# Per-group start of the input row statistics on the Vector engine, and unrolled last tile pairs on the Tensor engine with the final degree fold placed earlier

A Trainium2 kernel in raw Bass, reviewed for correctness before it was run.

## The reference

~~~python
import numpy as np
import jax
import jax.numpy as jnp
def _softmax(x, axis=-1):
    return jax.nn.softmax(x, axis=axis)
def _gelu(x):
    return jax.nn.gelu(x, approximate=True)
def _silu(x):
    return jax.nn.silu(x)
def _sigmoid(x):
    return jax.nn.sigmoid(x)
def _layernorm(x, axis=-1, eps=1e-05):
    m = jnp.mean(x, axis=axis, keepdims=True)
    v = jnp.var(x, axis=axis, keepdims=True)
    return (x - m) / jnp.sqrt(v + eps)
def _scatter_add(tgt, idx, src, axis=0):
    return tgt.at[idx].add(src)
def _segment_sum(src, seg, n):
    return jax.ops.segment_sum(src, seg, n)
kernel_name = 'mk_gps_d1_gnn_r8_fda3bc'
def setup_inputs(seed: int=0):
    np.random.seed(seed)
    _w = jnp.asarray
    def _rec_inputs():
        import jax
        import jax.numpy as jnp
        _gk = jax.random.key(seed)
        x = -0.000124 + 1 * jax.random.normal(jax.random.fold_in(_gk, 1), (6250, 256), jnp.float32)
        src = jax.random.randint(jax.random.fold_in(_gk, 2), (200000,), 0, 6250, jnp.int32)
        dst = jax.random.randint(jax.random.fold_in(_gk, 3), (200000,), 0, 6250, jnp.int32)
        _o = jnp.argsort(dst, stable=True)
        src = src[_o]
        dst = dst[_o]
        edge_weight = jax.random.uniform(jax.random.fold_in(_gk, 12), (200000,), jnp.float32, 0.0, 0.999999)
        return (x, src, dst, edge_weight)
    x, src, dst, edge_weight = _rec_inputs()
    def _L0_gnn_setup():
        import jax, jax.numpy as jnp
        import numpy as np
        N_NODES = 18870
        N_EDGES = 150000
        DIM = 256
        EPS = 1e-05
        def _layer_norm(x, g, b):
            mu = jnp.mean(x, axis=-1, keepdims=True)
            var = jnp.mean(jnp.square(x - mu), axis=-1, keepdims=True)
            return (x - mu) * jax.lax.rsqrt(var + EPS) * g + b
        def _gcn_conv(x, edge_index, edge_weight, W, b):
            n = x.shape[0]
            row, col = (edge_index[0], edge_index[1])
            loop = jnp.arange(n, dtype=row.dtype)
            row = jnp.concatenate([row, loop])
            col = jnp.concatenate([col, loop])
            ew = jnp.concatenate([edge_weight, jnp.ones((n,), dtype=x.dtype)])
            deg = jax.ops.segment_sum(ew, col, num_segments=n)
            dis = jnp.where(deg > 0, jax.lax.rsqrt(jnp.where(deg > 0, deg, 1.0)), 0.0)
            norm = dis[row] * ew * dis[col]
            h = x @ W.T
            msg = h[row] * norm[:, None]
            out = jax.ops.segment_sum(msg, col, num_segments=n)
            return out + b
        def _block(x, edge_index, edge_weight, g, bln, W, b):
            h = _layer_norm(x, g, bln)
            h = _gcn_conv(h, edge_index, edge_weight, W, b)
            h = jax.nn.relu(h)
            return x + h
        key = jax.random.key(seed)
        ks = jax.random.split(key, 8)
        s = 0.05
        return {'x': jax.random.normal(ks[0], (N_NODES, DIM), dtype=jnp.float32), 'edge_index': jax.random.randint(ks[1], (2, N_EDGES), 0, N_NODES, dtype=jnp.int64) if jax.config.jax_enable_x64 else jax.random.randint(ks[1], (2, N_EDGES), 0, N_NODES).astype(jnp.int32), 'edge_weight': jax.random.uniform(ks[2], (N_EDGES,), dtype=jnp.float32), 'ln6_g': jnp.ones((DIM,), jnp.float32), 'ln6_b': jnp.zeros((DIM,), jnp.float32), 'W6': jax.random.normal(ks[3], (DIM, DIM), jnp.float32) * s, 'b6': jnp.zeros((DIM,), jnp.float32), 'ln7_g': jnp.ones((DIM,), jnp.float32), 'ln7_b': jnp.zeros((DIM,), jnp.float32), 'W7': jax.random.normal(ks[4], (DIM, DIM), jnp.float32) * s, 'b7': jnp.zeros((DIM,), jnp.float32), 'Wp': jax.random.normal(ks[5], (DIM, DIM), jnp.float32) * s, 'bp': jnp.zeros((DIM,), jnp.float32)}
    _L0_gnn_all = _L0_gnn_setup()
    _L0_gnn_in = {k: v for k, v in _L0_gnn_all.items() if k in ('ln6_g', 'ln6_b', 'W6', 'b6', 'ln7_g', 'ln7_b', 'W7', 'b7', 'Wp', 'bp')}
    del _L0_gnn_all
    def _L0_mix_setup():
        import jax, jax.numpy as jnp
        import numpy as np
        NHEAD = 8
        ATT_EPS = 1e-06
        LN_EPS = 1e-05
        def _layernorm(x, g, b):
            mu = jnp.mean(x, axis=-1, keepdims=True)
            var = jnp.mean(jnp.square(x - mu), axis=-1, keepdims=True)
            return (x - mu) * jax.lax.rsqrt(var + LN_EPS) * g + b
        key = jax.random.key(seed)
        ks = jax.random.split(key, 7)
        N, L, C = (4, 2048, 256)
        s = 1.0 / np.sqrt(C)
        return {'x': jax.random.normal(ks[0], (N, L, C), jnp.float32), 'Wq': jax.random.normal(ks[1], (C, C), jnp.float32) * s, 'Wk': jax.random.normal(ks[2], (C, C), jnp.float32) * s, 'Wv': jax.random.normal(ks[3], (C, C), jnp.float32) * s, 'Wm': jax.random.normal(ks[4], (C, C), jnp.float32) * s, 'W1': jax.random.normal(ks[5], (2 * C, 2 * C), jnp.float32) * (1.0 / np.sqrt(2 * C)), 'W2': jax.random.normal(ks[6], (2 * C, C), jnp.float32) * (1.0 / np.sqrt(2 * C)), 'g1': jnp.ones((C,), jnp.float32), 'b1': jnp.zeros((C,), jnp.float32), 'g2': jnp.ones((C,), jnp.float32), 'b2': jnp.zeros((C,), jnp.float32)}
    _L0_mix_all = _L0_mix_setup()
    _L0_mix_in = {k: v for k, v in _L0_mix_all.items() if k in ('Wq', 'Wk', 'Wv', 'Wm', 'W1', 'W2', 'g1', 'b1', 'g2', 'b2')}
    del _L0_mix_all
    def _L0_ffn_setup():
        import jax, jax.numpy as jnp
        import numpy as np
        B, S, D, E, H, K = (4, 512, 256, 8, 512, 2)
        key = jax.random.key(seed)
        ks = jax.random.split(key, 6)
        x = jax.random.normal(ks[0], (B, S, D), jnp.float32)
        Wg = jax.random.normal(ks[1], (D, E), jnp.float32) * 0.02
        bg = jnp.zeros((E,), jnp.float32)
        W1 = jax.random.normal(ks[2], (E, D, H), jnp.float32) * 0.02
        b1 = jnp.zeros((E, H), jnp.float32)
        W2 = jax.random.normal(ks[3], (E, H, D), jnp.float32) * 0.02
        b2 = jnp.zeros((E, D), jnp.float32)
        return {'x': x, 'Wg': Wg, 'bg': bg, 'W1': W1, 'b1': b1, 'W2': W2, 'b2': b2}
    _L0_ffn_all = _L0_ffn_setup()
    _L0_ffn_in = {k: v for k, v in _L0_ffn_all.items() if k in ('Wg', 'bg', 'W1', 'b1', 'W2', 'b2')}
    del _L0_ffn_all
    return {'x': x, 'src': src, 'dst': dst, 'edge_weight': edge_weight, 'L0_gnn_ln6_g': _L0_gnn_in['ln6_g'], 'L0_gnn_ln6_b': _L0_gnn_in['ln6_b'], 'L0_gnn_W6': _L0_gnn_in['W6'], 'L0_gnn_b6': _L0_gnn_in['b6'], 'L0_gnn_ln7_g': _L0_gnn_in['ln7_g'], 'L0_gnn_ln7_b': _L0_gnn_in['ln7_b'], 'L0_gnn_W7': _L0_gnn_in['W7'], 'L0_gnn_b7': _L0_gnn_in['b7'], 'L0_gnn_Wp': _L0_gnn_in['Wp'], 'L0_gnn_bp': _L0_gnn_in['bp'], 'L0_mix_Wq': _L0_mix_in['Wq'], 'L0_mix_Wk': _L0_mix_in['Wk'], 'L0_mix_Wv': _L0_mix_in['Wv'], 'L0_mix_Wm': _L0_mix_in['Wm'], 'L0_mix_W1': _L0_mix_in['W1'], 'L0_mix_W2': _L0_mix_in['W2'], 'L0_mix_g1': _L0_mix_in['g1'], 'L0_mix_b1': _L0_mix_in['b1'], 'L0_mix_g2': _L0_mix_in['g2'], 'L0_mix_b2': _L0_mix_in['b2'], 'L0_ffn_Wg': _L0_ffn_in['Wg'], 'L0_ffn_bg': _L0_ffn_in['bg'], 'L0_ffn_W1': _L0_ffn_in['W1'], 'L0_ffn_b1': _L0_ffn_in['b1'], 'L0_ffn_W2': _L0_ffn_in['W2'], 'L0_ffn_b2': _L0_ffn_in['b2']}
def reference(x, src, dst, edge_weight, L0_gnn_ln6_g, L0_gnn_ln6_b, L0_gnn_W6, L0_gnn_b6, L0_gnn_ln7_g, L0_gnn_ln7_b, L0_gnn_W7, L0_gnn_b7, L0_gnn_Wp, L0_gnn_bp, L0_mix_Wq, L0_mix_Wk, L0_mix_Wv, L0_mix_Wm, L0_mix_W1, L0_mix_W2, L0_mix_g1, L0_mix_b1, L0_mix_g2, L0_mix_b2, L0_ffn_Wg, L0_ffn_bg, L0_ffn_W1, L0_ffn_b1, L0_ffn_W2, L0_ffn_b2):
    import jax
    import jax.numpy as jnp
    def _L0_gnn_ref(x, edge_index, edge_weight, ln6_g, ln6_b, W6, b6, ln7_g, ln7_b, W7, b7, Wp, bp):
        import jax, jax.numpy as jnp
        import numpy as np
        N_NODES = 18870
        N_EDGES = 150000
        DIM = 256
        EPS = 1e-05
        def _layer_norm(x, g, b):
            mu = jnp.mean(x, axis=-1, keepdims=True)
            var = jnp.mean(jnp.square(x - mu), axis=-1, keepdims=True)
            return (x - mu) * jax.lax.rsqrt(var + EPS) * g + b
        def _gcn_conv(x, edge_index, edge_weight, W, b):
            n = x.shape[0]
            row, col = (edge_index[0], edge_index[1])
            loop = jnp.arange(n, dtype=row.dtype)
            row = jnp.concatenate([row, loop])
            col = jnp.concatenate([col, loop])
            ew = jnp.concatenate([edge_weight, jnp.ones((n,), dtype=x.dtype)])
            deg = jax.ops.segment_sum(ew, col, num_segments=n)
            dis = jnp.where(deg > 0, jax.lax.rsqrt(jnp.where(deg > 0, deg, 1.0)), 0.0)
            norm = dis[row] * ew * dis[col]
            h = x @ W.T
            msg = h[row] * norm[:, None]
            out = jax.ops.segment_sum(msg, col, num_segments=n)
            return out + b
        def _block(x, edge_index, edge_weight, g, bln, W, b):
            h = _layer_norm(x, g, bln)
            h = _gcn_conv(h, edge_index, edge_weight, W, b)
            h = jax.nn.relu(h)
            return x + h
        x = _block(x, edge_index, edge_weight, ln6_g, ln6_b, W6, b6)
        x = _block(x, edge_index, edge_weight, ln7_g, ln7_b, W7, b7)
        return x @ Wp.T + bp
    def _L0_mix_ref(x, Wq, Wk, Wv, Wm, W1, W2, g1, b1, g2, b2):
        import jax, jax.numpy as jnp
        import numpy as np
        NHEAD = 8
        ATT_EPS = 1e-06
        LN_EPS = 1e-05
        def _layernorm(x, g, b):
            mu = jnp.mean(x, axis=-1, keepdims=True)
            var = jnp.mean(jnp.square(x - mu), axis=-1, keepdims=True)
            return (x - mu) * jax.lax.rsqrt(var + LN_EPS) * g + b
        N, L, C = x.shape
        H = NHEAD
        D = C // H
        q = (x @ Wq).reshape(N, L, H, D)
        k = (x @ Wk).reshape(N, L, H, D)
        v = (x @ Wv).reshape(N, L, H, D)
        Q = jax.nn.elu(q) + 1.0
        K = jax.nn.elu(k) + 1.0
        v = v / L
        KV = jnp.einsum('nshd,nshv->nhdv', K, v)
        Z = 1.0 / (jnp.einsum('nlhd,nhd->nlh', Q, K.sum(axis=1)) + ATT_EPS)
        msg = jnp.einsum('nlhd,nhdv,nlh->nlhv', Q, KV, Z) * L
        msg = msg.reshape(N, L, C) @ Wm
        msg = _layernorm(msg, g1, b1)
        h = jnp.concatenate([x, msg], axis=-1) @ W1
        h = jax.nn.relu(h) @ W2
        msg = _layernorm(h, g2, b2)
        return x + msg
    def _L0_ffn_ref(x, Wg, bg, W1, b1, W2, b2):
        import jax, jax.numpy as jnp
        import numpy as np
        B, S, D, E, H, K = (4, 512, 256, 8, 512, 2)
        Bv, Sv, Dv = x.shape
        gate_scores = x @ Wg + bg
        _, idx = jax.lax.top_k(gate_scores, K)
        mask = jax.nn.one_hot(idx, E, dtype=x.dtype).sum(axis=-2)
        xf = x.reshape(-1, Dv)
        mf = mask.reshape(-1, E)
        h = jax.nn.gelu(jnp.einsum('td,edh->teh', xf, W1) + b1[None], approximate=False)
        y = jnp.einsum('teh,ehd->ted', h, W2) + b2[None]
        out = jnp.einsum('ted,te->td', y, mf)
        return out.reshape(Bv, Sv, Dv)
    edge_index = jnp.stack([src, dst])
    xn = _layernorm(x, axis=-1)
    x = x + _L0_gnn_ref(xn, edge_index, edge_weight, L0_gnn_ln6_g, L0_gnn_ln6_b, L0_gnn_W6, L0_gnn_b6, L0_gnn_ln7_g, L0_gnn_ln7_b, L0_gnn_W7, L0_gnn_b7, L0_gnn_Wp, L0_gnn_bp) + _L0_mix_ref(xn[None], L0_mix_Wq, L0_mix_Wk, L0_mix_Wv, L0_mix_Wm, L0_mix_W1, L0_mix_W2, L0_mix_g1, L0_mix_b1, L0_mix_g2, L0_mix_b2)[0]
    x = x + _L0_ffn_ref(_layernorm(x, axis=-1)[None], L0_ffn_Wg, L0_ffn_bg, L0_ffn_W1, L0_ffn_b1, L0_ffn_W2, L0_ffn_b2)[0]
    return x
_drawn_inputs = setup_inputs
def setup_inputs(seed=0):
    import zlib
    import numpy as np
    out = dict(_drawn_inputs(seed))
    spreads = {'L0_gnn_ln6_g': (1.0, 0.6),
     'L0_gnn_ln6_b': (0.0, 0.32),
     'L0_gnn_b6': (0.0, 0.314),
     'L0_gnn_ln7_g': (1.0, 0.6),
     'L0_gnn_ln7_b': (0.0, 0.38),
     'L0_gnn_b7': (0.0, 0.321),
     'L0_gnn_bp': (0.0, 0.1),
     'L0_mix_g1': (1.0, 0.2),
     'L0_mix_b1': (0.0, 0.1),
     'L0_mix_g2': (1.0, 0.2),
     'L0_mix_b2': (0.0, 0.1),
     'L0_ffn_bg': (0.0, 0.1),
     'L0_ffn_b1': (0.0, 0.548),
     'L0_ffn_b2': (0.0, 0.1)}
    factors = {}
    for name, (base, spread) in spreads.items():
        noise = np.random.default_rng([zlib.crc32(name.encode()), seed]).standard_normal(out[name].shape)
        drawn = base * np.exp(spread * noise) if base else spread * noise
        out[name] = jnp.asarray(drawn.astype(out[name].dtype))
    for name, factor in factors.items():
        out[name] = (out[name] * factor).astype(out[name].dtype)
    return out
~~~

## The kernel before

This version passed the check below.

Parts that the change does not touch are left out, as marked.

~~~python
from contextlib import ExitStack
import numpy as np
import concourse.bass as bass
from concourse import mybir
ALU = mybir.AluOpType
ACT = mybir.ActivationFunctionType
AX = mybir.AxisListType
F32 = mybir.dt.float32
I32 = mybir.dt.int32
BF16 = mybir.dt.bfloat16
F16 = mybir.dt.float16
P = 128
N_NODES, N_EDGES, D = 6250, 200000, 256
KB = D // P
W = -(-N_NODES // P)
NCH = -(-N_EDGES // P)
U = 4
PIECES = 8
STATIC = U * PIECES
OWN = STATIC - 1
SLOTS = OWN
S_SLOTS = 16
EARLY = (8, 16)
LO_MIN = 1
DEG = OWN + 5
PACK = 4
FRONT = 8
NCOL = -(-(NCH + 1) // 8) * 8
NO_EDGES = NCH
RB = -(-NCH // P)
REST_FROM = NCOL + FRONT
DCOL = NCOL + FRONT
EDGE_LINKS = 6
HEADS, HD = 8, 32
HPB = P // HD
NE, HID = 8, 512
HBLK = HID // P
EW_COLS = NE * (KB * HID + HBLK * D)
EW_STEP = -(-EW_COLS // W // 8) * 8
Z_UP, W_UP, H_UP = 1024.0, 1024.0, 256.0
HALVES = ((0, 0), (0, 1), (1, 0))
EPS = 1e-5
ATT_EPS = 1e-6
Q, QN = 4, P // 4
PARTS = 3
XG = 7
CUTS = (0, 4 * XG, 6 * XG, W)
H_DVE = CUTS[2]
RSQRT_BITS = 0x5F3759DF
NEWTON = 3
LN_LINKS = 5 + 3 * NEWTON
L1_LINKS = 2 * LN_LINKS + 6
WEIGHT_LOADS = 20
N_CONSTS = 27
# ... lines 55 to 62 left out
def gps_kernel(nc, x, src_cols, dst_cols, ew_cols, dst_rows, vecs, W6T, W7T, WpT, Wq, Wk, Wv, Wm, W1, W2,
               ln_cols, mix_cols, Wg, bg, eW, eb1, eb2, out):
    with ExitStack() as ctx:
        def sb(name, shape, dt=F32):
            return ctx.enter_context(nc.sbuf_tensor(name, shape, dt))
        sems = {}
        class Sems:
            def __getitem__(self, name):
                if name not in sems:
                    sems[name] = ctx.enter_context(nc.semaphore(name))
# ... lines 73 to 75 left out
        xn_d = nc.dram_tensor("xn_d", [(W + 1) * P, D], F32).ap()
        h1_d = nc.dram_tensor("h1_d", [(W + 2) * P, D], F32).ap()
        h2_d = nc.dram_tensor("h2_d", [(W + 2) * P, D], F32).ap()
        x1_d = nc.dram_tensor("x1_d", [(W + 1) * P, D], F32).ap()
        r_d = nc.dram_tensor("r_d", [(W + 1) * P, D], F32).ap()
# ... lines 81 to 137 left out
        bank = [ctx.enter_context(nc.psum_tensor(f"bank{i}", [P, 512], F32)) for i in range(8)]
# ... lines 139 to 194 left out
        TABLES = 12
# ... lines 196 to 210 left out
        def _(sp):
# ... lines 212 to 214 left out
            for i in range(0, W, XG):
                sp.dma_start(xh[:, i:i + XG, :],
                             x[i * P:(i + XG) * P, :].rearrange("(t p) d -> p t d", p=P)).then_inc(s["x_in"], 16)
            n = 0
            for t, a in ((w6, W6T), (w7, W7T), (wp, WpT), (wq, Wq), (wk, Wk), (wv, Wv), (wm, Wm), (w1, W1), (w2, W2)):
# ... lines 220 to 240 left out
            def h1_rows(g):
                sp.dma_start(h1_d[(g * XG + 1) * P:((g + 1) * XG + 1) * P, :].rearrange("(t p) d -> p t d", p=P),
                             xh[:, g * XG:(g + 1) * XG, :]).then_inc(s["h1_out"], 16)
            tile(0, 0)
            with sp.Fori(0, CUTS[2] // 2) as p:
                tile(2 * p + 1, 1)
                tile(2 * p + 2, 0)
            for g in range(2):
                sp.wait_ge(s["h_act"], (g + 1) * XG)
                h1_rows(g)
            with sp.Fori(CUTS[2] // 2, (W - 1) // 2) as p:
                tile(2 * p + 1, 1)
                tile(2 * p + 2, 0)
            for g in range(2, H_DVE // XG):
                sp.wait_ge(s["h_act"], (g + 1) * XG)
                h1_rows(g)
            for t, n in ((H_DVE, 4), (H_DVE + 4, XG - 4)):
                sp.wait_ge(s["h_dve"], t + n - H_DVE)
                sp.dma_start(h1_d[(t + 1) * P:(t + n + 1) * P, :].rearrange("(t p) d -> p t d", p=P),
                             xh[:, t:t + n, :]).then_inc(s["h1_out"], 16)
            sp.wait_ge(s["blank_out"], 16 * 6)
            sp.wait_ge(s["kv_acc"], W)
            sp.wait_ge(s["h1_out"], 16 * (W // XG + 1))
            for b in range(2):
                sp.wait_ge(s[f"xn_out{b}"], 16 * ((W + 1 - b) // 2))
# ... lines 266 to 320 left out
        def _(pool):
# ... lines 322 to 410 left out
            def root_end(i):
                v, _, y, _ = root(i)
                pc.link(pool.tensor_scalar(v, v, 0.0, None, ALU.is_gt))
                pool.tensor_tensor(dis[:, 1 + CUTS[i]:1 + CUTS[i + 1]], y, v, ALU.mult).then_inc(s["dis_set"], 1)
            assert NEWTON == 3
            pool.wait_ge(s["tab_set"], TABLES)
# ... lines 417 to 465 left out
        def _(act):
            act.wait_ge(s["consts"], N_CONSTS)
            def xn_tile(t, b, p):
                act.wait_ge(s[f"xn_out{b}"], 16 * p)
                if not isinstance(t, int):
                    act.wait_ge(s["kv_acc"], t - 1)
                act.activation(t_b[b][:, :], xh[:, bass.ds(t, 1), :], ACT.Identity, scale=rstd_all[:, bass.ds(t, 1)],
                               bias=shift_all[:, bass.ds(t, 1)]).then_inc(s["xn_done"], 1)
            def turned(t):
# ... lines 475 to 483 left out
            def scaled(t):
                act.activation(xh[:, bass.ds(t, 1), :], xh[:, bass.ds(t, 1), :], ACT.Copy,
                               scale=dis[:, bass.ds(t + 1, 1)]).then_inc(s["h_act"], 1)
            def degrees_out(i):
                act.wait_ge(s["deg_fold"], i + 1)
                act.copy(deg_w[:, CUTS[i]:CUTS[i + 1]], bank[2][:, 0:CUTS[i + 1] - CUTS[i]]).then_inc(s["deg_out"], 1)
            def pair(p, scale=None, out=None):
                for b in (0, 1):
                    t = 2 * p + b
                    key_exp(t)
                    if scale is not None:
                        scaled(scale + 2 * b)
                    turned(t + 1)
                    if b == 0 and out is not None:
                        degrees_out(out)
                    if not isinstance(t, int):
                        xn_tile(t + 2, b, p + 1)
                    elif t + 2 < W:
                        act.wait_ge(s["kv_acc"], t + 1)
                        xn_tile(t + 2, b, p + 1)
                    if scale is not None:
                        scaled(scale + 2 * b + 1)
            act.wait_ge(s["shift_ps"], 3)
# ... lines 507 to 519 left out
            turned(0)
            first, second = CUTS[1] // 2, CUTS[2] // 2
            with act.Fori(0, first) as p:
                pair(p)
            pair(first, out=0)
            pair(first + 1)
            act.wait_ge(s["dis_set"], 1)
            with act.Fori(first + 2, second) as p:
                pair(p, scale=4 * p - 4 * (first + 2))
            n = 4 * (second - first - 2)
            pair(second, scale=n, out=1)
            pair(second + 1, scale=n + 4)
            assert n + 8 == CUTS[1]
            act.wait_ge(s["dis_set"], 2)
            pair(second + 2, scale=n + 8)
            degrees_out(2)
            key_exp(W - 1)
            with act.Fori(n + 12, H_DVE) as t:
                scaled(t)
            act.wait_ge(s["kv_acc"], W)
# ... lines 540 to 544 left out
            def next_h_scaled(w):
                act.wait_ge(s["h7_ps"], w + 1)
                act.wait_ge(s["h2_out"], 16 * w)
                act.activation(u4[:, :], wide(7), ACT.Copy, scale=dis[:, bass.ds(w, 1)]).then_inc(s["h2_done"], 1)
            with act.Fori(0, W) as w:
                act.wait_ge(s["xn1_tp"], w + 1)
                act.wait_ge(s["hh_ps"], w)
# ... lines 552 to 575 left out
            def window2(w, epilogue=True):
# ... lines 577 to 583 left out
                for e in range(NE):
                    if epilogue and e == 3:
                        act.wait_ge(s["z3_tp"], w + 1)
                        act.wait_ge(s["zc_set"], w + 1)
                        act.copy(zT[:, :, :], half(1)).then_inc(s["zn_set"], 1)
                    if epilogue and e == 5:
                        act.wait_ge(s["mt_ps"], w + 1)
                        act.wait_ge(s["b2_ps"], w)
# ... lines 592 to 598 left out
                    act.activation(hT_part[e % 2][0][:, :, :], hT[e % 2][:, :, :], ACT.Copy,
                                   scale=H_UP).then_inc(s["h_high"], 1)
            with act.Fori(0, W) as w:
                window2(w)
            window2(W)
            window2(W + 1, epilogue=False)
        def inv_sqrt(dve, ch, v, minus_half, y, t):
            dve.tensor_scalar(minus_half, v, -0.5, None, ALU.mult)
            ch.link(dve.tensor_scalar(y.bitcast(I32), v.bitcast(I32), 1, None, ALU.arith_shift_right))
            ch.link(dve.tensor_scalar(y.bitcast(I32), y.bitcast(I32), -1.0, float(RSQRT_BITS), ALU.mult, ALU.add))
            for _ in range(NEWTON):
                ch.link(dve.tensor_tensor(t, y, y, ALU.mult))
                ch.link(dve.tensor_tensor(t, t, minus_half, ALU.mult))
                ch.link(dve.scalar_tensor_tensor(out=y, in0=t, scalar=1.5, in1=y, op0=ALU.add, op1=ALU.mult))
        def layer_norm(dve, ch, *tiles):
            n = len(tiles)
            for i, (xin, _) in enumerate(tiles):
                last = dve.bn_stats(st[:, 6 * i:6 * i + 6], xin)
            ch.link(last)
            dve.sem_inc(s["gate"], 1)
            for i in range(n):
                last = dve.bn_aggr(mv[:, 2 * i:2 * i + 2], st[:, 6 * i:6 * i + 6])
            ch.link(last)
            var, minus_half, rs, tmp = (rstd[:, i * n:(i + 1) * n] for i in range(4))
            ch.link(dve.tensor_scalar(var, mv[:, 0:2 * n].rearrange("p (i a) -> p i a", a=2)[:, :, 1], EPS, None, ALU.add))
            inv_sqrt(dve, ch, var, minus_half, rs, tmp)
            return [dve.tensor_scalar(xout, xin, mv[:, 2 * i:2 * i + 1], rs[:, i:i + 1], ALU.subtract, ALU.mult)
                    for i, (xin, xout) in enumerate(tiles)]
        @block.vector
        def _(dve):
            ch = Chain(dve, s["dve_links"], 0, 0, 0)
            dve.wait_ge(s["rows_in"], 16)
            ch.link(dve.tensor_copy(drow_f, drow_i))
            dve.tensor_reduce(cmin, drow_f, AX.X, ALU.min)
            ch.link(dve.tensor_reduce(cmax, drow_f, AX.X, ALU.max))
            dve.wait_ge(s["consts"], N_CONSTS)
            wins = win_first[:, 0:W].unsqueeze(2).to_broadcast([P, W, RB])
            ch.link(dve.tensor_scalar(cmin, cmin, float(1 - P), None, ALU.add))
            dve.tensor_tensor(touch[0], wins, cmin.unsqueeze(1).to_broadcast([P, W, RB]), ALU.is_ge)
            ch.link(dve.tensor_tensor(touch[1], wins, cmax.unsqueeze(1).to_broadcast([P, W, RB]), ALU.is_le))
            ch.link(dve.tensor_tensor(touch[0], touch[0], touch[1], ALU.mult))
            ids = chunk_id[:, :].unsqueeze(1).to_broadcast([P, W, RB])
            ch.link(dve.tensor_tensor(touch[1], touch[0], ids, ALU.mult))
            ch.link(dve.tensor_tensor(touch[2], touch[1], touch[0], ALU.add))
            dve.tensor_reduce(range_part[:, W:2 * W], touch[2], AX.X, ALU.max).then_inc(s["prep_set"], 1)
            ch.link(dve.tensor_scalar(touch[0], touch[0], float(NCH), None, ALU.mult))
            ch.link(dve.tensor_tensor(touch[0], touch[0], touch[1], ALU.subtract))
            dve.tensor_reduce(range_part[:, 0:W], touch[0], AX.X, ALU.max).then_inc(s["prep_set"], 1)
            dve.tensor_reduce(pick, ident[:, :].rearrange("p (n c) -> p c n", c=PACK), AX.X, ALU.add)
            for q in range(Q):
                dve.tensor_reduce(fold[:, q, q * QN:(q + 1) * QN], ident[:, :].rearrange("p (n c) -> p n c", c=PACK), AX.X,
                                  ALU.add).then_inc(s["prep_set"], 1)
            dve.wait_ge(s["edges_in"], 16 * 3)
            dve.tensor_scalar(ints_q, dst_i, QN.bit_length() - 1, None, ALU.arith_shift_right).then_inc(s["prep_set"], 1)
            dve.tensor_scalar(ints_n, dst_i, QN - 1, None, ALU.bitwise_and).then_inc(s["prep_set"], 1)
            dve.wait_ge(s["x_in"], 16 * (W // XG))
            with dve.Fori(0, W // XG) as g:
                for i in range(XG):
                    dve.bn_stats(st_all[:, bass.ds(g * XG + i, 1), :].rearrange("p a b -> p (a b)"),
                                 xh[:, bass.ds(g * XG + i, 1), :].rearrange("p a b -> p (a b)")).then_inc(s["bn_all"], 1)
            dve.wait_ge(s["range_max"], 1)
            def row(i):
                return rg[:, i, :]
            first, last, prev, lo, eq, gap, shared, n_all, n_deg = (row(i) for i in range(9))
            ch.link(dve.tensor_scalar(first, range_all[0:1, 0:W], -1.0, float(NCH), ALU.mult, ALU.add))
            dve.tensor_scalar(last, range_all[0:1, W:2 * W], -1.0, None, ALU.add)
            dve.memset(rg[:, 2, 0:1], -1.0)
            ch.link(dve.tensor_scalar(rg[:, 2, 1:W], range_all[0:1, W:2 * W - 1], -1.0, None, ALU.add))
            ch.link(dve.tensor_scalar(lo, last, float(1 - OWN), float(LO_MIN), ALU.add, ALU.max))
            dve.tensor_tensor(eq, first, prev, ALU.is_equal)
            ch.link(dve.tensor_tensor(gap, lo, prev, ALU.subtract))
            ch.link(dve.scalar_tensor_tensor(out=eq, in0=prev, scalar=float(LO_MIN + OWN - 1), in1=eq, op0=ALU.is_ge,
                                             op1=ALU.mult))
            ch.link(dve.scalar_tensor_tensor(out=shared, in0=gap, scalar=2.0, in1=eq, op0=ALU.is_ge, op1=ALU.mult))
            ch.link(dve.tensor_tensor(n_deg, lo, first, ALU.subtract))
            ch.link(dve.tensor_tensor(n_all, n_deg, shared, ALU.subtract))
            ch.link(dve.tensor_scalar(n_all, n_all, 1.0, None, ALU.max))
            ch.link(dve.tensor_scalar(n_deg, n_deg, float(OWN - DEG), 1.0, ALU.add, ALU.max))
            step, a, b = 1, 7, 9
            while step < W:
                dve.tensor_copy(rg[:, b:b + 2, 0:step], rg[:, a:a + 2, 0:step])
                ch.link(dve.tensor_tensor(rg[:, b:b + 2, step:W], rg[:, a:a + 2, step:W], rg[:, a:a + 2, 0:W - step], ALU.add))
                a, b, step = b, (11 if b == 9 else 9), 2 * step
            total = rg[:, a, W - 1:W]
            base, base_deg, spare, spare2 = row(13), row(14), row(15), row(4)
            dve.tensor_tensor(base, row(a), n_all, ALU.subtract)
            ch.link(dve.tensor_tensor(base_deg, row(a + 1), n_deg, ALU.subtract))
            t_set = s["tab_set"]
            dve.tensor_copy(tab[:, T_LO, W:W + 1], lo[:, 0:1])
            dve.tensor_copy(tab[:, T_LO, 0:W], lo).then_inc(t_set, 1)
            dve.memset(tab[:, T_SHARED, W:W + 1], NO_EDGES)
            dve.tensor_copy(tab[:, T_N, 0:W], n_all).then_inc(t_set, 1)
            dve.tensor_copy(tab[:, T_DN, 0:W], n_deg).then_inc(t_set, 1)
            dve.tensor_copy(tab[:, T_BASE, 0:W], base).then_inc(t_set, 1)
            dve.tensor_scalar(tab[:, T_BASE2, 0:W], base, total, None, ALU.add).then_inc(t_set, 1)
            dve.tensor_copy(tab[:, T_DBASE, 0:W], base_deg).then_inc(t_set, 1)
            ch.link(dve.scalar_tensor_tensor(out=spare, in0=prev, scalar=float(-NO_EDGES), in1=shared, op0=ALU.add,
                                             op1=ALU.mult))
            dve.tensor_scalar(tab[:, T_SHARED, 0:W], spare, float(NO_EDGES), None, ALU.add).then_inc(t_set, 1)
            ch.link(dve.tensor_tensor(gap, lo, n_all, ALU.subtract))
            dve.tensor_scalar(tab[:, T_REST, 0:W], gap, 1.0, None, ALU.add).then_inc(t_set, 1)
            ch.link(dve.scalar_tensor_tensor(out=gap, in0=base, scalar=float(REST_FROM), in1=gap, op0=ALU.add,
                                             op1=ALU.subtract))
            dve.tensor_copy(tab[:, T_OFF, 0:W], gap).then_inc(t_set, 1)
            dve.tensor_scalar(tab[:, T_OFF2, 0:W], gap, total, None, ALU.add).then_inc(t_set, 1)
# ... lines 704 to 706 left out
            dve.scalar_tensor_tensor(out=tab[:, T_DOFF, 0:W], in0=base_deg, scalar=float(REST_FROM), in1=spare2,
                                     op0=ALU.add, op1=ALU.subtract).then_inc(t_set, 1)
            dve.wait_ge(s["bn_all"], W)
            def stat(i):
                return st_all[:, :, i]
            dve.tensor_tensor(w_s1[:, :], stat(1), stat(4), ALU.subtract)
            dve.tensor_tensor(w_s2[:, :], stat(2), stat(5), ALU.add)
# ... lines 714 to 732 left out
            def degrees(t, b):
                lo = own_column(dve, t)
                cols = bass.ds(lo + (OWN - DEG + FRONT), DEG)
                if not isinstance(t, int):
                    dve.wait_ge(s["deg_ps"], t - 1)
                dve.tensor_tensor(oh_q, dst_q[:, cols].unsqueeze(1).to_broadcast([P, Q, DEG]),
# ... lines 739 to 762 left out
            def rows_h(t):
                dve.wait_ge(s["h_ps"], t + 1)
                dve.scalar_tensor_tensor(out=xh[:, bass.ds(t, 1), :].rearrange("p a b -> p (a b)"), in0=wide(7),
                                         scalar=rstd2_all[:, bass.ds(t, 1)], in1=u8[:, :], op0=ALU.mult,
                                         op1=ALU.add).then_inc(s["h_set"], 1)
# ... lines 768 to 771 left out
            degrees_sum(0, 0)
            with dve.Fori(0, (W - 1) // 2) as p:
                for b in (1, 0):
                    t = 2 * p + (1 - b)
# ... lines 776 to 779 left out
                    degrees_sum(t + 1, b)
            last_w = slice(CUTS[2], W)
            dve.wait_ge(s["deg_out"], len(CUTS) - 1)
            deg, y, mh, tmp = (v[:, last_w] for v in (deg_w, w_s1, w_s2, w_s3))
            ch.link(dve.tensor_scalar(deg, deg, 1.0, None, ALU.add))
            ch.link(dve.tensor_scalar(dis[:, 1 + CUTS[2]:], deg, 0.0, None, ALU.is_gt))
            ch.link(dve.tensor_scalar(deg, deg, float(np.finfo(np.float32).tiny), None, ALU.max))
            inv_sqrt(dve, ch, deg, mh, y, tmp)
            dve.tensor_tensor(dis[:, 1 + CUTS[2]:], dis[:, 1 + CUTS[2]:], y, ALU.mult).then_inc(s["dis_set"], 1)
            keys(W - 1)
            rows_h(W - 1)
            dve.wait_ge(s["dis_set"], len(CUTS) - 1)
            dve.wait_ge(s["h_set"], W)
            for t in range(H_DVE, W):
                dve.tensor_scalar(xh[:, t, :], xh[:, t, :], dis[:, t + 1:t + 2], None, ALU.mult).then_inc(s["h_dve"], 1)
            dve.wait_ge(s["kv_acc"], W)
            dve.tensor_copy(u5[:, :], wide(5)).then_inc(s["kxT_set"], 1)
            dve.wait_ge(s["deg_fold"], len(CUTS))
            for k in range(KB):
                dve.tensor_tensor(kvx[:, k, 0:P].rearrange("p (h d) -> p h d", h=HPB),
                                  half(3)[:, k, :].rearrange("p (h d) -> p h d", h=HPB),
                                  headmask[:, :].unsqueeze(2).to_broadcast([P, HPB, HD]), ALU.mult)
                last = dve.tensor_scalar(kvx[:, k, P:P + HPB], headmask[:, :], bank[5 + k][:, D:D + 1], None, ALU.mult)
            last.then_inc(s["kvx_set"], 1)
            dve.tensor_tensor(vec[:, 5, :], vec[:, 4, :], vec[:, 2, :], ALU.add)
            dve.memset(u3[:, :], 0.0).then_inc(s["z1_done"], 1)
# ... lines 806 to 814 left out
            def scatter_rest(lo, after, off):
                with dve.Fori(after - 1, lo, 1) as c:
                    dve.wait_ge(s["rest_used"], c + off + 1)
                    dve.tensor_copy(idx_r[:, :], src_row[:, bass.ds(c, 1)]).then_inc(s["idx_rest_set"], 1)
# ... lines 819 to 832 left out
            for k in range(5):
                scatter_group(0, k, lo, shared)
            def window1(w, last=False):
                tc = Chain(dve, s["dve_links"], ch.n, L1_LINKS, w)
                lo = own_column(dve, w)
# ... lines 838 to 905 left out
                assert tc.n == tc.per, tc.n
            with dve.Fori(0, W - 1) as w:
                window1(w)
            window1(W - 1, last=True)
            dve.wait_ge(s["x1_out"], 16 * W)
            dve.wait_ge(s["r_out"], 16 * W)
# ... lines 912 to 929 left out
            def window2(w, msgs=True, epilogue=True):
# ... lines 931 to 942 left out
                for k in range(PIECES):
                    if k:
                        hidden_low(w, k - 1)
                    if msgs and k == 6:
                        set_rest(1, w)
                        scatter_rest(lo, after, off)
                    if k > 1:
                        add_expert(w, k - 2)
                    if msgs and k + 4 < PIECES:
                        scatter_group(v, k + 4, lo)
                    if msgs and k == 3:
                        after, off = rest_columns(dve, 1, w)
                        lo_next, shared, v_next = own_column(dve, w + 1), shared_column(dve, w + 1), (W + w + 1) * STATIC
                    if msgs and k == 3:
                        dve.wait_ge(s["self2_in"], 16 * (w + 1))
                        dve.scalar_tensor_tensor(out=hself[:, :], in0=hself[:, :], scalar=dis[:, bass.ds(w + 1, 1)],
                                                 in1=vec[:, 1, :], op0=ALU.mult, op1=ALU.add).then_inc(s["self2_done"], 1)
                    if msgs and k == 5:
                        dve.wait_ge(s["main_set"], v + STATIC)
                        set_window(1, w + 1, w + 1)
                        scatter_group(v_next, 0, lo_next, shared)
                    if msgs and k == 6:
                        scatter_group(v_next, 1, lo_next)
                    if msgs and k == 7:
                        scatter_group(v_next, 2, lo_next)
                    if epilogue and k == 1:
                        dve.wait_ge(s["p_ps"], w + 1)
                        dve.wait_ge(s["r_in"], 16 * (w + 1))
# ... lines 971 to 973 left out
                        layer_norm(dve, tc, (u4[:, :], u5[:, :]))[0].then_inc(s["z3_done"], 1)
                    if epilogue and k == 4:
                        dve.wait_ge(s["g_ps"], w + 1)
                        tc.link(dve.tensor_tensor(lg[:, :], bank[3][:, 0:NE], bgr[:, :], ALU.add))
# ... lines 978 to 984 left out
                        dve.tensor_scalar(mask_n[:, :], rank[:, :], 2.0, None, ALU.is_lt).then_inc(s["mask_done"], 1)
                    if epilogue and k == 6:
                        dve.wait_ge(s["b2_ps"], w + 1)
                        dve.wait_ge(s["facc"], (NE + 1) * w + 1)
# ... lines 989 to 1004 left out
                add_expert(w, NE - 1)
            with dve.Fori(0, W) as w:
                window2(w)
            window2(W, msgs=False)
            window2(W + 1, msgs=False, epilogue=False)
        @block.tensor
        def _(pe):
# ... lines 1012 to 1018 left out
            pe.wait_ge(s["weights_in"], 16 * WEIGHT_LOADS)
            def mm(out_ap, lhsT, rhs, first, last, **kw):
                return pe.matmul(out_ap, lhsT, rhs, start=first, stop=last, **kw)
            for i, wt in enumerate((w6, w7)):
                for k in range(KB):
# ... lines 1024 to 1039 left out
            def by_rows(b, xt, wt, done, bias=None):
                if bias is not None:
                    mm(wide(b), ones_row[:, :], bias, True, False)
                for k in range(KB):
                    m = mm(wide(b), xt[:, k, :], wt[:, k, :], bias is None and k == 0, k == KB - 1)
                m.then_inc(done, 1)
            def turn(t, b):
                pe.wait_ge(s["xn_done"], t + 1)
                pe.wait_ge(s["xT_set"], t)
                flip(1, t_b[b], s["xn_tp"])
            def degrees(t, b):
                pe.wait_ge(s["deg_set"], t + 1)
                if not isinstance(t, int):
                    pe.wait_ge(s["deg_read"], t - 1)
                for g in range(DEG // PACK):
                    mm(deg_bank(b), oh_node[b][:, g, :, :].rearrange("p n c -> p (n c)"),
                       oh_w[b][:, :, :, g * PACK:(g + 1) * PACK].rearrange("p a q c -> p (a q) c"), g == 0, True,
                       skip_group_check=True)
            def degrees_rest(b, n, base):
                with pe.Fori(0, n, 1) as i:
                    pe.wait_ge(s["deg_rest_set"], base + i + 1)
                    mm(deg_bank(b), ohr_node.rearrange("p n c -> p (n c)"), ohr_w.rearrange("p a q c -> p (a q) c"), False, True,
                       skip_group_check=True).then_inc(s["deg_rest_used"], 1)
                mm(bank[4 * b][0:1, D:D + 1], zero_tile[:, 0:1], zero_tile[:, 0:1], True, True).then_inc(s["deg_ps"], 1)
            def degrees_fold(i):
                pe.wait_ge(s["prep_set"], 2 + Q)
                pe.wait_ge(s["deg_sum"], CUTS[i + 1])
                pe.wait_ge(s["deg_out"], i)
                for q in range(Q):
                    m = mm(bank[2][:, 0:CUTS[i + 1] - CUTS[i]], fold[:, q, :], deg_m[:, CUTS[i]:CUTS[i + 1], q], q == 0,
                           q == Q - 1)
                m.then_inc(s["deg_fold"], 1)
            def tile(t):
                pe.wait_ge(s["xT_set"], t + 1)
                by_rows(3, xT, wk, s["k_ps"])
                pe.wait_ge(s["h_set"], t)
                by_rows(7, xT, w6, s["h_ps"])
            def key_rows(t, b):
                pe.wait_ge(s["k_done"], t + 1)
                for k in range(KB):
                    mm(wide(5 + k), t_b[b][:, k * P:(k + 1) * P], u1[:, :], False, True, skip_group_check=True)
                for k in range(KB):
                    m = mm(bank[5 + k][:, D:D + 1], u1[:, k * P:(k + 1) * P], valid[:, bass.ds(t, 1)], False, True,
                           skip_group_check=True)
                m.then_inc(s["kv_acc"], 1)
            def pair(p, fold_part=None):
                for b in (1, 0):
                    t = 2 * p + (1 - b)
                    ranges = degree_table(pe, t + 1)
                    turn(t + 1, b)
                    if b and fold_part is not None:
                        degrees_fold(fold_part)
                    degrees(t + 1, b)
                    degrees_rest(b, *ranges)
                    key_rows(t, 1 - b)
                    tile(t + 1)
            pe.wait_ge(s["tab_set"], TABLES)
            turn(0, 0)
            tile(0)
            degrees(0, 0)
            degrees_rest(0, *degree_table(pe, 0))
            with pe.Fori(0, CUTS[1] // 2) as p:
                pair(p)
            pair(CUTS[1] // 2, 0)
            with pe.Fori(CUTS[1] // 2 + 1, CUTS[2] // 2) as p:
                pair(p)
            pair(CUTS[2] // 2, 1)
            with pe.Fori(CUTS[2] // 2 + 1, (W - 1) // 2) as p:
                pair(p)
            degrees_fold(2)
            key_rows(W - 1, 0)
            pe.wait_ge(s["kxT_set"], KB)
            for k in range(KB):
                for i in range(KB):
                    m = mm(half(3)[:, k, :], (u5, u6)[i][:, k * P:(k + 1) * P], wv[:, i, k * P:(k + 1) * P], i == 0, i == KB - 1)
            m.then_inc(s["deg_fold"], 1)
            def messages(turn, v, k, fresh=False):
                pe.wait_ge(s["main_set"], v + k * U + U)
                for q in range(k * U, k * U + U):
                    if q:
                        pe.wait_ge(s[f"main_in{q - 1}"], 16 * (turn + 1))
                    mm(acc, ss[:, q % S_SLOTS, :], gs[:, q - 1 if q else OWN - 1, :], fresh and q == 0, True,
                       skip_group_check=True).then_inc(s["main_used"], 1)
            def rest_messages(n, base):
                with pe.Fori(0, n, 1) as i:
                    pe.wait_ge(s["rest_set"], base + i + (REST_FROM + 1))
                    pe.wait_ge(s["rest_in"], (base + i) * 16 + 16)
                    mm(acc, sr[:, :], gr[:, :], False, True, skip_group_check=True).then_inc(s["rest_used"], 1)
            pe.wait_ge(s["kvx_set"], 1)
            pe.wait_ge(s["tab_set"], TABLES)
            def next_h_turn(w):
                pe.wait_ge(s["z1_done"], w + 1)
                pe.wait_ge(s["z1T_set"], w)
                flip(1, u3, s["z1_tp"])
            def next_h(w):
                pe.wait_ge(s["z1T_set"], w + 1)
                pe.wait_ge(s["h2_done"], w)
                by_rows(7, zT, w7, s["h7_ps"], bias=hb[:, 1, :])
            pe.wait_ge(s["xn_in"], 16)
            flip(5, u1, s["xn1_tp"])
            with pe.Fori(0, W) as w:
                v = w * STATIC
                pe.wait_ge(s["acc_read"], w)
                pe.wait_ge(s["self_in"], 16 * (w + 1))
                mm(acc, ident[:, :], hself[:, :], True, True).then_inc(s["self_used"], 1)
                for k in range(PIECES):
                    messages(w, v, k)
                    if k == 0:
                        pe.wait_ge(s["xn1T_set"], w + 1)
                        pe.wait_ge(s["q_done"], w)
                        for j in range(KB):
                            for i in range(KB):
                                m = mm(half(2)[:, j, :], wq[:, i, j * P:(j + 1) * P], xT[:, i, :], i == 0, i == KB - 1)
                        m.then_inc(s["q_ps"], 1)
                    if k == 2:
# ... lines 1155 to 1194 left out
            def hidden(w, e):
                pe.wait_ge(s["zc_set"], w + 1)
                pe.wait_ge(s["gelu_done"], HBLK * (NE * w + max(e - 1, 0)))
                for j in range(HBLK):
                    for i in range(KB):
                        for a, b in HALVES:
                            m = mm(bank[(6, 2)[e % 2]][:, j * P:(j + 1) * P], ew1[a][:, e, i, j * P:(j + 1) * P],
                                   nT_part[b][:, i, :], i == 0 and (a, b) == HALVES[0],
                                   i == KB - 1 and (a, b) == HALVES[-1])
                m.then_inc(s["hid_ps"], 1)
            def expert_out(w, e):
                pe.wait_ge(s["h_low"], NE * w + e + 1)
                pe.wait_ge(s["facc"], (NE + 1) * w + (e if e >= 2 else 0))
                for i in range(HBLK):
                    for b, a in HALVES:
                        m = mm(wide((7, 5)[e % 2]), hT_part[e % 2][b][:, i, :], ew2[a][:, e, i, :],
                               i == 0 and (b, a) == HALVES[0], i == HBLK - 1 and (b, a) == HALVES[-1])
                m.then_inc(s["y_ps"], 1)
            def window2(w, msgs=True, epilogue=True):
# ... lines 1214 to 1216 left out
                for k in range(PIECES):
                    if msgs and k < 7:
                        messages(W + w, v, k, fresh=True)
                    if epilogue and k == 0:
                        pe.wait_ge(s["x2_done"], w + 1)
                        pe.wait_ge(s["zn_set"], w)
                        flip(1, u3, s["x2_tp"])
                    if epilogue and k == 1:
                        pe.wait_ge(s["x2T_set"], w + 1)
                        pe.wait_ge(s["x3b_done"], w)
                        by_rows(4, xT, wp, s["p_ps"])
                    if epilogue and k == 3:
                        pe.wait_ge(s["z3_done"], w + 1)
                        flip(1, u5, s["z3_tp"])
                    if epilogue and k == 4:
                        pe.wait_ge(s["zn_set"], w + 1)
                        pe.wait_ge(s["maskT_set"], w)
                        for i in range(KB):
                            m = mm(bank[3][:, 0:NE], zT[:, i, :], wg[:, i, :], i == 0, i == KB - 1)
                        m.then_inc(s["g_ps"], 1)
                    if epilogue and k == 5:
                        pe.wait_ge(s["mask_done"], w + 1)
                        pe.transpose(bank[3][0:NE, P // 2:P // 2 + P], mask_n[:, :], ident[:, :]).then_inc(s["mt_ps"], 1)
                    if epilogue and k == 6:
                        pe.wait_ge(s["maskT_set"], w + 1)
                        pe.wait_ge(s["x3_done"], w + 1)
                        mm(wide(4), maskT[:, :], eb2r[:, :], True, True).then_inc(s["b2_ps"], 1)
                    hidden(w, k)
                    if msgs and k == 7:
                        messages(W + w, v, k, fresh=True)
                        rest_messages(n_rest, base)
                    if k:
                        expert_out(w, k - 1)
                    if msgs and k == 6:
                        n_rest, base = rest_table(pe, 1, w)
                expert_out(w, NE - 1)
            with pe.Fori(0, W) as w:
                window2(w)
            window2(W, msgs=False)
            window2(W + 1, msgs=False, epilogue=False)
def kernel(**inputs):
    import concourse.bacc as bacc
    from concourse.bass_utils import run_bass_kernel_spmd
    a = {k: np.ascontiguousarray(v) for k, v in inputs.items()}
# ... lines 1261 to 1284 left out
    }
    nc = bacc.Bacc("TRN2", target_bir_lowering=False, num_devices=1)
    args = [nc.dram_tensor(f"in_{n}", v.shape, mybir.dt.from_np(v.dtype), kind="ExternalInput").ap()
            for n, v in arrays.items()]
    out = nc.dram_tensor("out", ((W + 2) * P, D), F32, kind="ExternalOutput").ap()
# ... lines 1290 to 1293 left out
~~~

## The change

The row statistics of `x` should begin as soon as the first group of seven tiles has arrived, instead of after all 49 tiles. The Vector engine therefore walks the seven load groups in a static loop, waits for each group's count on `x_in`, and runs seven `bn_stats` per group. On the Tensor engine the last two tile pairs are unrolled, so that the last degree fold can be issued before the last tile's key and GCN matmuls. The degree sums then reach ScalarE and the last `dis` columns sooner.

~~~diff
--- before.py
+++ after.py
@@ -650,13 +650,12 @@
                                   ALU.add).then_inc(s["prep_set"], 1)
             dve.wait_ge(s["edges_in"], 16 * 3)
             dve.tensor_scalar(ints_q, dst_i, QN.bit_length() - 1, None, ALU.arith_shift_right).then_inc(s["prep_set"], 1)
             dve.tensor_scalar(ints_n, dst_i, QN - 1, None, ALU.bitwise_and).then_inc(s["prep_set"], 1)
-            dve.wait_ge(s["x_in"], 16 * (W // XG))
-            with dve.Fori(0, W // XG) as g:
-                for i in range(XG):
-                    dve.bn_stats(st_all[:, bass.ds(g * XG + i, 1), :].rearrange("p a b -> p (a b)"),
-                                 xh[:, bass.ds(g * XG + i, 1), :].rearrange("p a b -> p (a b)")).then_inc(s["bn_all"], 1)
+            for g in range(W // XG):
+                dve.wait_ge(s["x_in"], 16 * (g + 1))
+                for t in range(g * XG, (g + 1) * XG):
+                    dve.bn_stats(st_all[:, t, :], xh[:, t, :]).then_inc(s["bn_all"], 1)
             dve.wait_ge(s["range_max"], 1)
             def row(i):
                 return rg[:, i, :]
             first, last, prev, lo, eq, gap, shared, n_all, n_deg = (row(i) for i in range(9))
@@ -1081,9 +1080,9 @@
                 for k in range(KB):
                     m = mm(bank[5 + k][:, D:D + 1], u1[:, k * P:(k + 1) * P], valid[:, bass.ds(t, 1)], False, True,
                            skip_group_check=True)
                 m.then_inc(s["kv_acc"], 1)
-            def pair(p, fold_part=None):
+            def pair(p, fold_part=None, last=False):
                 for b in (1, 0):
                     t = 2 * p + (1 - b)
                     ranges = degree_table(pe, t + 1)
                     turn(t + 1, b)
@@ -1091,8 +1090,10 @@
                         degrees_fold(fold_part)
                     degrees(t + 1, b)
                     degrees_rest(b, *ranges)
                     key_rows(t, 1 - b)
+                    if last and not b:
+                        degrees_fold(len(CUTS) - 2)
                     tile(t + 1)
             pe.wait_ge(s["tab_set"], TABLES)
             turn(0, 0)
             tile(0)
@@ -1103,11 +1104,10 @@
             pair(CUTS[1] // 2, 0)
             with pe.Fori(CUTS[1] // 2 + 1, CUTS[2] // 2) as p:
                 pair(p)
             pair(CUTS[2] // 2, 1)
-            with pe.Fori(CUTS[2] // 2 + 1, (W - 1) // 2) as p:
-                pair(p)
-            degrees_fold(2)
+            pair(CUTS[2] // 2 + 1)
+            pair((W - 1) // 2 - 1, last=True)
             key_rows(W - 1, 0)
             pe.wait_ge(s["kxT_set"], KB)
             for k in range(KB):
                 for i in range(KB):
~~~

## The check

The check is the build for the chip, then a run in the instruction-level simulator with its race detector on. The run must end, and the outputs must be finite and agree with the reference within bounds. The ways it can end:

A. it passes
B. a data race: two accesses to the same memory (SBUF, PSUM or DRAM) that nothing orders, a PSUM bank conflict among them
C. a semaphore race: a wait that different increments can meet, or an increment or clear that is not ordered with a wait and can change what the wait sees
D. deadlock or hang: instructions wait on each other for ever, whether the build finds the cycle, the simulator stops, or the run times out
E. NaN or inf turns up in an output or on the way
F. wrong values: finite, but they differ from the reference by more than the check allows
G. a read of memory that was never written or still holds another tile's data, or an access out of bounds
H. the build refuses the kernel: no space, an operand or instruction that the hardware rules do not allow, or a check of the builder such as low-precision accumulation
I. the chip stops the program with an error

## The review, before the run

**Input loads and `x_in` (least trusted).** With W = 49 and XG = 7, SP issues seven DMAs in a row: `sp.dma_start(xh[:, i:i + XG, :], ...).then_inc(s["x_in"], 16)`. Nothing shown makes SP wait between them. Each moves 128 × 7 × 256 × 4 = 917,504 bytes, so several are in flight together.

The old code waited once, for `16 * (W // XG)` = 112. That value needs every increment, so completion order did not matter. The new code waits for `16 * (g + 1)`: 16, 32, 48, 64, 80, 96, 112. Only the last is the full total.

At 16, the count can come from load 0, from load 1, or from a mix of their per-engine increments. The Trainium skill's page "DMA: Bandwidth & Descriptors" says that DMAs on one issuing queue do not complete in FIFO order. It also says that two in-flight DMAs sharing a semaphore can pass an intermediate wait before the earlier one has landed, and it asks for one semaphore per in-flight slot. `bn_stats(st_all[:, 0, :], xh[:, 0, :])` can then read bytes that load 0 is still writing.

The rest of the kernel follows that rule. The overlapping `xn` stores use `xn_out0` and `xn_out1`, and the gathers use `main_in{q}` per slot. `edges_in`, `weights_in`, `blank_out` and `h1_out` are waited on at their totals. If same-queue order were accepted, the two `xn_out` semaphores would be needless. A race detector should object to the first partial wait. It would more likely report the ambiguous semaphore than the memory overlap on `xh` behind it.

**Statistics operands: safe.** `st_all[:, t, :]` and `xh[:, t, :]` select the same columns as the old dynamic slices. `bn_all` still gets 49 increments against `wait_ge(s["bn_all"], W)`. The last `x_in` wait is still 112, so later users of `xh` stay ordered.

**Trip count: safe.** CUTS = (0, 28, 42, 49). The old loop ran p = 22 and 23. The new calls are `pair(22)` and `pair(23, last=True)`.

**Skipped `deg_read` wait.** Integer `t` disables `pe.wait_ge(s["deg_read"], t - 1)` for tiles 45 to 48. The passing version already skipped it for 29, 30, 43 and 44. `degrees_fold` covers 29 and 43 through `deg_sum` >= 28 and >= 42. Tiles 30 and 44 had `deg_set` >= t + 1, which the Vector engine raises after `degrees_sum(t - 2)` in its program. Tiles 45 to 48 have the same cover, and the parity bank does not change the argument.

**Moved fold and deadlock: safe as far as shown.** `degrees_fold(2)` now stands after `degrees(48)`, `degrees_rest` and `key_rows(47)`, before `tile(48)`. It needs `deg_sum` >= 49, which `degrees_sum(48)` provides at the end of the Vector loop's t = 47 step. That step's key and row work should need tile 47, already issued, since `keys(W - 1)` and `rows_h(W - 1)` come after the loop. It also needs `deg_out` >= 2, which ScalarE gives in `pair(second, out=1)` at p = 21. `degrees_out(2)` precedes `key_exp(48)` on ScalarE, so the earlier fold adds no cycle.

**Banks and counts: safe.** The fold writes bank 2 columns 0 to 6 after `deg_out` >= 2 freed the previous fold. The tile matmuls use banks 3 and 7, the transpose bank 1, key rows banks 5 and 6, and degrees banks 0 and 4. `deg_fold` still reaches 3 for ScalarE and 4 for the Vector engine.

**Numerics and build: safe.** Arithmetic and accumulation order within each bank are unchanged, and integer indices were already used in `pair(14)`, `pair(21)` and `key_rows(W - 1, 0)`.

The way out for a pass is a checker that treats same-queue DMA completions as ordered.

Chances: A 18%, B 10%, C 64%, D 3%, E 1%, F 1%, G 1%, H 1%, I 1%.

Forecast: C.

## The result

The version failed with a semaphore race.

~~~text
SemaphoreRace: DVE (I-17698) waits for semaphore $102 x_in >= 16, which can be met by SP (I-56) (incremented it to 16) and also by SP (I-62) (incremented it to 112): on hardware the wait may pass after either.
~~~

## The repair

A later version passed the same check. Against the failing version:

~~~diff
--- before.py
+++ after.py
@@ -38,18 +38,19 @@
 EW_COLS = NE * (KB * HID + HBLK * D)
 EW_STEP = -(-EW_COLS // W // 8) * 8
 Z_UP, W_UP, H_UP = 1024.0, 1024.0, 256.0
 HALVES = ((0, 0), (0, 1), (1, 0))
 EPS = 1e-5
 ATT_EPS = 1e-6
 Q, QN = 4, P // 4
 PARTS = 3
 XG = 7
+X_FIRST = 3
 CUTS = (0, 4 * XG, 6 * XG, W)
 H_DVE = CUTS[2]
 RSQRT_BITS = 0x5F3759DF
 NEWTON = 3
 LN_LINKS = 5 + 3 * NEWTON
 L1_LINKS = 2 * LN_LINKS + 6
 WEIGHT_LOADS = 20
 N_CONSTS = 27
 assert W % 2 == 1 and W % XG == 0 and Q * W <= 256 and DEG % PACK == 0 and PACK * QN == P
@@ -208,19 +209,20 @@
         def degree_table(eng, w):
             return lookup(eng, T_DN, w, 1, NCOL), lookup(eng, T_DBASE, w, 0, W * NCOL)
         @block.sync
         def _(sp):
             sp.dma_start(drow_i, dst_rows).then_inc(s["rows_in"], 16)
             for dst_t, src_t in ((dst_i, dst_cols), (ew[:, :], ew_cols), (src_row[:, :], src_cols)):
                 sp.dma_start(dst_t, src_t).then_inc(s["edges_in"], 16)
             for i in range(0, W, XG):
                 sp.dma_start(xh[:, i:i + XG, :],
-                             x[i * P:(i + XG) * P, :].rearrange("(t p) d -> p t d", p=P)).then_inc(s["x_in"], 16)
+                             x[i * P:(i + XG) * P, :].rearrange("(t p) d -> p t d", p=P)
+                             ).then_inc(s["x_first" if i < X_FIRST * XG else "x_in"], 16)
             n = 0
             for t, a in ((w6, W6T), (w7, W7T), (wp, WpT), (wq, Wq), (wk, Wk), (wv, Wv), (wm, Wm), (w1, W1), (w2, W2)):
                 sp.dma_start(t[:, :, :], a.rearrange("(k p) n -> p k n", p=P)).then_inc(s["weights_in"], 16)
                 n += 1
             for i in range(5):
                 sp.dma_start(vec[:, i, :], vecs[i:i + 1, :].to_broadcast([P, D])).then_inc(s["weights_in"], 16)
                 n += 1
             with nc.allow_non_contiguous_dma(reason="a few columns"):
                 sp.dma_start(lncol[:, :, :], ln_cols).then_inc(s["weights_in"], 16)
@@ -646,19 +648,19 @@
             dve.tensor_reduce(range_part[:, 0:W], touch[0], AX.X, ALU.max).then_inc(s["prep_set"], 1)
             dve.tensor_reduce(pick, ident[:, :].rearrange("p (n c) -> p c n", c=PACK), AX.X, ALU.add)
             for q in range(Q):
                 dve.tensor_reduce(fold[:, q, q * QN:(q + 1) * QN], ident[:, :].rearrange("p (n c) -> p n c", c=PACK), AX.X,
                                   ALU.add).then_inc(s["prep_set"], 1)
             dve.wait_ge(s["edges_in"], 16 * 3)
             dve.tensor_scalar(ints_q, dst_i, QN.bit_length() - 1, None, ALU.arith_shift_right).then_inc(s["prep_set"], 1)
             dve.tensor_scalar(ints_n, dst_i, QN - 1, None, ALU.bitwise_and).then_inc(s["prep_set"], 1)
             for g in range(W // XG):
-                dve.wait_ge(s["x_in"], 16 * (g + 1))
+                dve.wait_ge(s["x_first" if g < X_FIRST else "x_in"], 16 * (X_FIRST if g < X_FIRST else W // XG - X_FIRST))
                 for t in range(g * XG, (g + 1) * XG):
                     dve.bn_stats(st_all[:, t, :], xh[:, t, :]).then_inc(s["bn_all"], 1)
             dve.wait_ge(s["range_max"], 1)
             def row(i):
                 return rg[:, i, :]
             first, last, prev, lo, eq, gap, shared, n_all, n_deg = (row(i) for i in range(9))
             ch.link(dve.tensor_scalar(first, range_all[0:1, 0:W], -1.0, float(NCH), ALU.mult, ALU.add))
             dve.tensor_scalar(last, range_all[0:1, W:2 * W], -1.0, None, ALU.add)
             dve.memset(rg[:, 2, 0:1], -1.0)
~~~

## Which parts matter

Each of these was run through the same check:

- only the part of the repair at lines 47 to 47 (from `CUTS = (0, 4 * XG, 6 * XG, W)`) of the failing version: failed with a semaphore race, as before
- the repair without its part at lines 217 to 217 (from `x[i * P:(i + XG) * P, :].rearrange("(t p) d -> p t d", p=P)).then_inc(`) of the failing version: deadlocked ("DeadlockException: Deadlock detected! / simulate(): machine quiescent with 17 timeline(s) still parked — deadlock: /   core 0 I-16981: parked on SemWait { wait: SyncWait { sync_type: semaphore, id: 185, ant_name: Some("stats_set"), wait_mode: sem_ge_imm, wait_value: Some(1), wait_reg: None }, receive_overhead_ns: 4 }")
- the repair without its part at lines 655 to 655 (from `dve.wait_ge(s["x_in"], 16 * (g + 1))`) of the failing version: failed with a semaphore race, as before

## Why

**The fault.** SP issues seven loads of `xh`, and each ends in `.then_inc(s["x_in"], 16)`. SP waits for none of them before it issues the next. The changed Vector code reads partial counts of that one semaphore: `dve.wait_ge(s["x_in"], 16 * (g + 1))`, which asks for 16, 32, 48, 64, 80, 96 and 112 as g goes from 0 to 6.

**How the message comes about.** The only printed Vector wait for 16 on `x_in` is the one at g = 0, so I-17698 is that wait. The seven loads add up to 7 × 16 = 112. I-56 brought the count to 16 and I-62 brought it to 112. The two numbers span seven instructions, which fits the seven loads in issue order.

The checker takes these increments as unordered among themselves. A wait for 16 is then met by whichever load finishes first, I-62 as well as I-56. Passing it does not show that load 0 has landed, yet `bn_stats(st_all[:, t, :], xh[:, t, :])` reads load 0's tiles next. The waits from 32 to 96 have the same flaw by the same reasoning. The wait for 112 does not, because it needs every increment. That is why the old single wait at `16 * (W // XG)` passed.

**What the repair does.** It sends the loads with i = 0, 7 and 14 to `x_first` and the other four to `x_in`. The Vector engine waits for 48 = 3 × 16 on `x_first` when g < 3, and for 64 = 4 × 16 on `x_in` otherwise. Both are full totals, so completion order inside either set no longer matters. This cures the fault and does not merely quiet the check. The price is granularity: there are two start points instead of seven, still earlier than one wait for all 49 tiles.

**What the runs of parts show.**
- `X_FIRST = 3` alone changes nothing and fails as before. It only names the split.
- With the SP line left as it was, `x_first` is never incremented. The first wait of the statistics loop, for 48, can then never be met, and the run deadlocked. The printed waiter, I-16981 on `stats_set`, is one of 17 parked timelines. Who sets `stats_set` is not printed. That it lies behind the blocked statistics loop is an inference.
- With the Vector line left as it was, the partial waits stay on `x_in`, now shared by four loads, and the run fails with a semaphore race again. `x_in` would also stop at 64, so the later wait for 80 could not be met. The check reported the race first.

So the SP line and the Vector line are both needed, and the constant serves them.

**What has nothing to do with it.** The Tensor engine changes, which are the unrolled `pair(CUTS[2] // 2 + 1)`, `pair((W - 1) // 2 - 1, last=True)` and the earlier `degrees_fold`, are untouched by the repair and pass with it. The same holds for the static indices in `bn_stats`.

**Not settled.** Seven semaphores, one per load, would keep the failing version's seven start points, if this kernel can still allocate that many. This is not run.

## On a chip

Yes, it could do harm: the Trainium skill's page "DMA: Bandwidth & Descriptors" says that two in-flight DMAs sharing a semaphore can fill an intermediate count before the earlier one has landed, and reports stale partitions seen that way on trn2. By its rule each of these 128-partition loads runs on 16 engines, so eight engines that have each finished two loads already give 16, while other engines are still writing load 0. `bn_stats` could then take row statistics from old bytes and give wrong values with no error; no chip run is shown.

## The review in hindsight

The review was right in cause and letter. The deciding step was to list the waits "16, 32, 48, 64, 80, 96, 112. Only the last is the full total" against seven loads that SP issues with no wait between them, and then to see that the old wait at 112 had been indifferent to order.

Comparing with the rest of the kernel helped: `edges_in`, `weights_in` and `h1_out` are waited on at their totals. It also foresaw that the semaphore would be reported before any overlap on `xh`. Clearing the moved fold, the skipped `deg_read` waits and the banks is borne out, since the repaired version keeps those lines and passes.

## What to carry to other kernels

When one wait for a batch of DMAs is split into waits for parts of it, check whether the parts share a semaphore. A partial count on a semaphore with several DMAs in flight that were issued with no wait between them does not say which of them has landed, even when one queue issued them all; wait for the full total through the last of them. Give each part that is awaited separately its own semaphore, wait for that part's total, and change the increment side and the wait side together: here, moving only the waits deadlocked, and moving only the increments left the race.
